# Two normalised 3x3 convolutions with routed experts, sign weights and residuals

A Trainium2 kernel in raw Bass, and a series of changes to it. Each change is traced through the code, then its result is given.

The kernel takes 16 images of 128 channels on 32 by 32 planes through two layers. The first layer normalises each image by group, mixes four expert kernels with routing weights and convolves: image 0 tap by tap into `pd`, the later images through six transform points per tile of four rows in `pb`, `pa` and `pe_`. The second layer normalises again, splits the plane into `hi` and `lo` parts and convolves them with the signs of `w_sign` in `pc`, or for the last image in `pb`, `pa`, `pe_` and `pd`. PE runs the convolutions and the small group-statistic matmuls, ACT forms means, squares, routing weights and SiLU, DVE mixes kernels and does the transforms, and Pool and SP take powers, residuals and loads. Each engine runs one straight program, and hand-counted semaphores order the programs against each other.

## The inputs

The reference program's inputs, by name, type and shape:

~~~text
x: float32 [16, 128, 32, 32]
L0_conv_w_route: float32 [4, 128]
L0_conv_b_route: float32 [4]
L0_conv_w_experts: float32 [4, 128, 128, 3, 3]
L0_conv_bn_gamma: float32 [128]
L0_conv_bn_beta: float32 [128]
L0_conv_bn_mean: float32 [128]
L0_conv_bn_var: float32 [128]
L1_conv_W: float32 [128, 128, 3, 3]
~~~

## The kernel

This version passes the check below. Parts that the changes do not touch are left out, as marked.

~~~python
from contextlib import ExitStack
import numpy as np
import concourse.bass as bass
from concourse import mybir
F32 = mybir.dt.float32
F16 = mybir.dt.float16
I32 = mybir.dt.int32
ALU = mybir.AluOpType
ACT = mybir.ActivationFunctionType
B, C, H, W = 16, 128, 32, 32
E, K = 4, 3
HW = H * W
GSIZE = 4
PH = H + 2
KCO = K * C
BANK = 512
GN_EPS = 1e-5
BN_EPS = 1e-5
ACT_SCALE = 256.0
TILES, TROWS = H // 4, 4
POINTS = 6
M1, M2, P1, P2, P0, PINF = range(POINTS)
INVERSE_SCALE = -1.0 / 6.0
K_ZERO, K_INF = -1.5, -6.0
P1_SUM = 6.0
G0, G2, G1 = 0, 1, 2
KX_ORDER = (1, 0, 2)
KX_PLACE = {kx: n for n, kx in enumerate(KX_ORDER)}
DIRECT_PARTS = ((G1, 0, 1), (G1, 1, 3), (G0, 0, 3), (G2, 0, 3))
SLOT_ROW = {G0: 0, G1: 1, G2: 2}
TAP_ORDER = (4, 3, 5, 1, 0, 2, 7, 6, 8)
MID, IN = 0, 1
LAG = 3
CHAINS = B + LAG
LATE = 1
LAST_TILES = 6
LAST_ROWS = LAST_TILES * TROWS
LAST_REST = H - LAST_ROWS + 1
LAST_SCALE = 64.0
RING = 3
QUARTERS = 4
WARM = (40, 8, 15, 26)
FIRST_MIX = tuple((p, x) for p in range(4) for x in (1, 2, 3))
P_GAMMA, P_BETA, P_MEAN, P_VAR, P_WROUTE, P_BROUTE, P_COLS = 0, 1, 2, 3, 4, 8, 12
def build(nc, x, w_experts, w_sign, params, out):
# ... lines 46 to 49 left out
    with ExitStack() as ctx:
        def sb(name, shape, dt=F32):
            return ctx.enter_context(nc.sbuf_tensor(name, shape, dt))
        def psum(name, shape):
            return ctx.enter_context(nc.psum_tensor(name, shape, F32))
        def sem(name):
            return ctx.enter_context(nc.semaphore(name))
        X = sb("X", [C, B, PH, W])
        we = sb("we", [C, K, K, E, C])
        U = [sb(f"U{p}", [C, K, KCO]) for p in range(RING)]
        UM = [sb(f"UM{p}", [C, 4, KCO]) for p in range(2)]
# ... lines 61 to 64 left out
        V = [sb(f"V{p}", [C, TILES, POINTS, W]) for p in range(2)]
# ... lines 66 to 220 left out
        ND = 1
        DVE_RESIDUAL = (0, B - 1)
        def img(i):
            return X[:, i, 1:1 + H, :].rearrange("p h w -> p (h w)")
        def quarter(q):
            n = HW // QUARTERS
            return img(0)[:, q * n:(q + 1) * n]
        def flat(ap):
            return ap.rearrange("p a b -> p (a b)")
        def flat3(ap):
            return ap.rearrange("p t k w -> p (t k w)")
        def wait(eng, s, n):
            if n > 0:
                eng.wait_ge(s, n)
        def rank(t):
            return max(t - ND, 0)
        def mixes_before(t):
            return len(DIRECT_PARTS) * (E - 1) * min(t, ND) + (E - 1) * rank(t)
        def firsts_before(t):
            return len(DIRECT_PARTS) * min(t, ND) + rank(t)
        def kernel_part(u, part):
            slot, a, b = DIRECT_PARTS[part]
            return u[:, slot, a * C:b * C].rearrange("p (k n) -> p k n", k=b - a)
# ... lines 244 to 246 left out
        def expert(e):
            return we[:].rearrange("p g k e n -> p (g k) e n")[:, :, e, :]
        def nine(u):
            return u[:].rearrange("p g (k n) -> p (g k) n", k=K)
        def tap_weights(row, kx):
            return row[:, KX_PLACE[kx] * C:(KX_PLACE[kx] + 1) * C]
        def direct_bank(i):
            return (pc, pd)[i + 2 - ND]
        def cols(c):
            return (IN if c < LAG else MID), (2 if c < B else 1)
        def small_bank(c):
            return pc[:, c - 1, :] if c in (1, 2) else ps[:]
        def in_one(c):
            return LAG <= c < CHAINS - 1
        def nm(c, k):
            return stats[:, c, k:k + 1]
        def spread(c, k):
            return stats[:, c, 3 - k:4 - k]
        def gstats(c, a, b, step=1):
            return small_bank(c)[:, 256 + 4 * c + a:256 + 4 * c + b:step]
        def gnm(c, k):
            return gstats(c, k, k + 1)
        def gvar(c, k):
            return gstats(c, 3 - k, 4 - k)
        def gnm_chain(c):
            return c + 1 if c < LAG else LAG + 1
        def logits(c):
            return flat3(pa[:])[:, 0:E] if c == 0 else small_bank(c)[:, 128 + E * c:128 + E * (c + 1)]
        def dma_added_before(i):
            return sum(1 for j in range(i % 2, i, 2) if j not in DVE_RESIDUAL)
        def h_before(i):
            return sum(1 for j in DVE_RESIDUAL if j < i)
# ... lines 279 to 285 left out
        def silus(i):
            return i + 1 + (i == B - 1)
        def his(i):
            return i + 2
        def plane(part, i):
            return part[i % 2][:, 0:HW].rearrange("p (h w) -> p h w", w=W)
# ... lines 292 to 297 left out
        def columns_to(c):
            return sum(cols(k)[1] - cols(k)[0] for k in range(1, c + 1))
        def mixed_to(part, x):
            return FIRST_MIX.index((part, x)) + 1
        def reach(k, first, last, size):
            return max(first, 1 - k), min(last, size + 1 - k)
# ... lines 304 to 306 left out
            def load(i):
                sp.dma_start(img(i), x_v[i, :, :]).then_inc(x_loaded[i], 16)
# ... lines 309 to 335 left out
        def _(pool):
# ... lines 337 to 363 left out
            g.tensor_tensor(bn_rs[:], bn_ve[:], nhalf[:, 0:1], ALU.pow).then_inc(bn_rs_ready, 1)
            for c in range(LAG):
                power(c)
            for t in range(ND):
                if t not in DVE_RESIDUAL:
                    residual(t)
            for t in range(1, B + 1):
                power(t + LAG - 1)
                if 0 <= t - 2 < B - LATE:
                    add_output(t - 2)
                if ND <= t < B and t not in DVE_RESIDUAL:
                    residual(t)
        @block.tensor
        def _(pe):
            mm_ = nc.tensor.matmul
            def warm(products):
                for n in range(products):
                    mm_(pd[:, 0, 0:C], ones16[:], ones16[:], start=True, stop=True)
            def first_group_mean():
                pe.wait_ge(agg_ready, 1)
                mm_(gnm(0, IN), gneg[:], agg[0][:, 0:1], start=True, stop=True).then_inc(gnm_ready, 1)
            def wait_bank(c):
                if c > 2:
                    wait(pe, nbias_mid_ready, c - LAG)
                    pe.wait_ge(nbias_in_ready, 1)
                    pe.wait_ge(centre_ready, 2 * (min(c, B) - 1))
                    pe.wait_ge(dev_ready, min(c, B) - 1)
                    pe.wait_ge(th_ready, min(c, B))
            def group_mean(c):
                k = cols(c)[0]
                if k == IN:
                    pe.wait_ge(nm_in_ready, c + 1)
                else:
                    pe.wait_ge(nm_mid_ready, c - LAG + 1)
                wait_bank(c)
                mm_(gnm(c, k), gmat[:], nm(c, k), start=True, stop=True).then_inc(gnm_ready, 1)
            def group_var(c):
                k = cols(c)[0]
                if c == 0:
                    pe.wait_ge(first_spread_ready, 1)
                else:
                    pe.wait_ge(spread_ready, columns_to(c))
                    if c < LAG:
                        pe.wait_ge(centre_ready, 2 * c)
                data = first_spread_col[:] if c == 0 else spread(c, k)
                mm_(gvar(c, k), gmat[:], data, start=True, stop=True).then_inc(gvar_ready, 1)
            def group_stats(c):
                if c < B:
                    pe.wait_ge(nm_in_ready, c + 1)
                pe.wait_ge(nm_mid_ready, c - LAG + 1)
                pe.wait_ge(spread_ready, columns_to(c))
                wait_bank(c)
                step = 1 if c < B else 3
                mm_(gstats(c, 0, 4, step), gmat[:], stats[:, c, 0:4:step], start=True, stop=True).then_inc(gvar_ready, 1)
            def route_logits(i):
                pe.wait_ge(pooled_ready, i + 1)
                mm_(logits(i), ones[:], pooled[:, i, :], start=True, stop=True).then_inc(logits_ready, 1)
            def direct_part(i, part, half, some=slice(None)):
                slot, a, b = DIRECT_PARTS[part]
                taps = KX_ORDER[a:b]
                ky = SLOT_ROW[slot]
                last = part == len(DIRECT_PARTS) - 1
                if half == 0:
                    pe.wait_ge(xn_top_ready, 1)
                else:
                    pe.wait_ge(xn_ready, 1)
                pe.wait_ge(mixed, mixed_to(part, E - 1))
                r0, r1 = reach(ky, half * (H // 2), (half + 1) * (H // 2), H)
                rows = direct_bank(i)[:, half, :].rearrange("p (h w) -> p h w", w=W)
                for kx in taps[some]:
                    c0, c1 = reach(kx, 0, W, W)
                    mm = mm_(rows[:, r0 - half * (H // 2):r1 - half * (H // 2), c0:c1],
                             tap_weights(U[i % RING][:, slot, :], kx),
                             xn[:, r0 + ky:r1 + ky, c0 + kx - 1:c1 + kx - 1],
                             start=(part == 0), stop=(last and kx == taps[-1]))
                if last and kx == taps[-1]:
                    mm.then_inc(direct_ready, 1)
            def point(t, bank, j, k, weights):
                for n, kx in enumerate(KX_ORDER):
                    c0, c1 = reach(kx, 0, W, W)
                    mm = mm_(bank[:, :, j, c0:c1], tap_weights(weights, kx),
                             V[t % 2][:, :, k, c0 + kx - 1:c1 + kx - 1], start=(n == 0), stop=(n == K - 1))
                return mm
            def minus_points(t):
                r = rank(t)
                pe.wait_ge(v_ready, 5 * r + 2)
                wait(pe, minus_ready, r)
                for j, k in enumerate((M1, M2)):
                    pe.wait_ge(kernel_ready, 4 * r + k + 1)
                    mm = point(t, pb, j, k, UM[t % 2][:, k, :])
                mm.then_inc(m_ready, 1)
            def plus_points(t):
                r = rank(t)
                pe.wait_ge(v_ready, 5 * r + 4)
                wait(pe, sums_ready, 2 * r)
                for j, k in enumerate((P1, P2)):
                    pe.wait_ge(kernel_ready, 4 * r + k + 1)
                    mm = point(t, pa, j, k, UM[t % 2][:, k, :])
                mm.then_inc(m_ready, 1)
            def end_points(t):
                r = rank(t)
                pe.wait_ge(v_ready, 5 * r + 5)
                wait(pe, y_ready, 4 * r)
                for j, (k, slot) in enumerate(((P0, G0), (PINF, G2))):
                    mm = point(t, pe_, j, k, U[t % RING][:, slot, :])
                mm.then_inc(m_ready, 1)
            def product(i, part, tap, first, last):
                ky, kx = tap // K, tap % K
                r0, r1 = reach(ky, first // W, last // W, H)
                c0, c1 = reach(kx, 0, W, W)
                rows = pc[:, first // BANK, 0:last - first].rearrange("p (h w) -> p h w", w=W)
                mm = mm_(rows[:, r0 - first // W:r1 - first // W, c0:c1], ws[:, tap * C:(tap + 1) * C],
                         plane((hi, lo)[part], i)[:, r0 + ky - 1:r1 + ky - 1, c0 + kx - 1:c1 + kx - 1],
                         start=(part == 0 and tap == TAP_ORDER[0]), stop=(part == 1 and tap == TAP_ORDER[-1]))
                if part == 1 and tap == TAP_ORDER[-1]:
                    mm.then_inc(conv_ready, 1)
            def sign_half(i, part, half, taps=TAP_ORDER):
                if part == 0:
                    pe.wait_ge(hi_ready, 1 if i == half == 0 else his(i))
                    if half == 0:
                        wait(pe, evacuated, min(i, B - LATE))
                else:
                    pe.wait_ge(lo_ready, i + 1)
                for tap in taps:
                    product(i, part, tap, half * BANK, (half + 1) * BANK)
            def last_pair(part, n):
                r = rank(B)
                bank, points = ((pb, (M1, M2)), (pa, (P1, P2)), (pe_, (P0, PINF)))[n]
                if part == 0:
                    pe.wait_ge(last_hi_ready, n + 1)
# ... lines 494 to 500 left out
                else:
                    pe.wait_ge(last_lo_ready, n + 1)
                for j, k in enumerate(points):
                    weights = ws[:, (k - P0) * 2 * KCO:((k - P0) * 2 + 1) * KCO] if k >= P0 else wpoint[:, k, :]
                    for m, kx in enumerate(KX_ORDER):
                        c0, c1 = reach(kx, 0, W, W)
                        mm = mm_(bank[:, 0:LAST_TILES, j, c0:c1], weights[:, kx * C:(kx + 1) * C],
                                 last_points((hi, lo)[part])[:, :, k, c0 + kx - 1:c1 + kx - 1],
                                 start=(part == j == m == 0), stop=(part == j == 1 and m == K - 1))
                if part == 1:
                    mm.then_inc(last_m_ready, 1)
            def last_residual():
                pe.wait_ge(silu_ready, 1)
# ... lines 514 to 516 left out
            def last_direct(part):
                (pe.wait_ge(last_hi_ready, 4) if part == 0 else pe.wait_ge(last_lo_ready, 4))
                rows = pd[:, 0, 0:(H - LAST_ROWS) * W].rearrange("p (h w) -> p h w", w=W)
                for tap in TAP_ORDER:
                    ky, kx = tap // K, tap % K
                    r0, r1 = reach(ky, LAST_ROWS, H, H)
                    c0, c1 = reach(kx, 0, W, W)
                    first = r0 + ky - 1 - (LAST_ROWS - 1)
                    mm = mm_(rows[:, r0 - LAST_ROWS:r1 - LAST_ROWS, c0:c1], ws[:, tap * C:(tap + 1) * C],
                             last_rest((hi, lo)[part])[:, first:first + r1 - r0, c0 + kx - 1:c1 + kx - 1],
                             start=False, stop=(part == 1 and tap == TAP_ORDER[-1]))
                if part == 1:
                    mm.then_inc(last_m_ready, 1)
            def sign_conv_last():
                for n in range(2):
                    last_pair(0, n)
                    last_pair(1, n)
                last_direct(0)
                last_direct(1)
                last_pair(0, 2)
                last_pair(1, 2)
            pe.wait_ge(zeroed, 2)
            warm(WARM[0])
            pe.wait_ge(zeroed, 3)
            pe.wait_ge(gmat_ready, 2)
            first_group_mean()
            warm(WARM[1])
            group_var(0)
            warm(WARM[2])
            route_logits(0)
            warm(WARM[3])
            direct_part(0, 0, 0)
            direct_part(0, 0, 1)
            direct_part(0, 1, 0, slice(0, 1))
            group_mean(1)
            direct_part(0, 1, 0, slice(1, 2))
            direct_part(0, 1, 1, slice(0, 1))
            group_var(1)
            direct_part(0, 1, 1, slice(1, 2))
            direct_part(0, 2, 0, slice(0, 1))
            route_logits(1)
            direct_part(0, 2, 0, slice(1, 3))
            group_mean(2)
            direct_part(0, 2, 1)
            direct_part(0, 3, 0, slice(0, 1))
            group_var(2)
            direct_part(0, 3, 0, slice(1, 3))
            direct_part(0, 3, 1, slice(0, 1))
            route_logits(2)
            direct_part(0, 3, 1, slice(1, 3))
            for t in range(1, B + 1):
                c = t + LAG - 1
                if t < B:
                    minus_points(t)
                    if t > 1:
                        group_stats(c)
                        sign_half(t - 2, 1, 1, TAP_ORDER[-1:])
                    plus_points(t)
                    if t == 1:
                        group_stats(c)
                    end_points(t)
                if t == 1:
                    pe.wait_ge(ws_ready, 1)
                if t == B:
                    sign_conv_last()
                elif t == B - 1:
                    sign_half(t - 1, 0, 0)
                    sign_half(t - 1, 0, 1, TAP_ORDER[:5])
                    group_mean(c + 1)
                    sign_half(t - 1, 0, 1, TAP_ORDER[5:])
                    sign_half(t - 1, 1, 0, TAP_ORDER[:5])
                    last_residual()
                    group_var(c + 1)
                    sign_half(t - 1, 1, 0, TAP_ORDER[5:])
                    sign_half(t - 1, 1, 1)
                else:
                    sign_half(t - 1, 0, 0)
                    sign_half(t - 1, 0, 1)
                    if c < B:
# ... lines 596 to 599 left out
        def _(act):
            activation = nc.scalar.activation
            def mean_in(i):
                act.wait_ge(x_loaded[i], 16)
                wait(act, nm_in_ready, i)
                activation(junk["mean"][:], img(i), ACT.Identity, scale=-1.0 / HW,
                           accum_out=nm(i, IN)).then_inc(nm_in_ready, 1)
            def var_in(i):
                act.wait_ge(nm_in_ready, i + 1)
                wait(act, var_in_ready, i)
                activation(junk["var"][:], img(i), ACT.Square, bias=nm(i, IN),
                           accum_out=var[:, i, IN:IN + 1]).then_inc(var_in_ready, 1)
            def mean_mid(i):
                c = i + LAG
                act.wait_ge(silu_ready, silus(i))
                activation(nm(c, MID), ysum[:, i:i + 1], ACT.Identity, bias=nm(i, IN),
                           scale=-1.0 / HW).then_inc(nm_mid_ready, 1)
            def var_mid(i):
                c = i + LAG
                wait_h(act, i)
                act.wait_ge(nm_mid_ready, i + 1)
                wait(act, var_mid_ready, i)
                activation(junk["mid"][:], img(i), ACT.Square, bias=nm(c, MID),
                           accum_out=var[:, c, MID:MID + 1]).then_inc(var_mid_ready, 1)
# ... lines 624 to 651 left out
            def squares(c):
                a, b = cols(c)
                if not in_one(c):
                    act.wait_ge(gnm_ready, gnm_chain(c))
                if c == CHAINS - 1:
                    act.wait_ge(last_gm_ready, 1)
                if b > IN:
                    act.wait_ge(nm_in_ready, c + 1)
                if a == MID:
                    act.wait_ge(nm_mid_ready, c - LAG + 1)
                if in_one(c):
                    act.wait_ge(base_ready, 1)
                    activation(dev2[:, c, a:b], stats[:, c, a:b], ACT.Square, bias=base[:, 0:1]).then_inc(dev2_ready, 1)
                else:
                    activation(dev2[:, c, a:b], gnm(c, a), ACT.Square, bias=nm(c, a),
                               scale=-1.0).then_inc(dev2_ready, 1)
            def add_variance(c, k):
                act.wait_ge(dev2_ready, c)
                if k == IN:
                    act.wait_ge(var_in_ready, c + 1)
                else:
                    act.wait_ge(var_mid_ready, c - LAG + 1)
                activation(spread(c, k), dev2[:, c, k:k + 1], ACT.Identity, bias=var[:, c, k:k + 1],
                           scale=float(HW)).then_inc(spread_ready, 1)
# ... lines 676 to 680 left out
            def deviations(c):
                squares(c)
                deviation(c)
                add_variance(c, IN)
            def variance(c):
                k = cols(c)[0]
                last = c == CHAINS - 1
                act.wait_ge(gvar_ready, c + 1)
                activation(ve[:, c, k:k + 1], gvar(c, k), ACT.Identity, bias=epsilon[:, last:last + 1],
                           scale=1.0 / (HW * (LAST_SCALE if last else ACT_SCALE) ** 2)).then_inc(ve_ready, 1)
            def variances(c):
                a, b = cols(c)
                act.wait_ge(gvar_ready, c + 1)
                activation(gdev2[:, c, a:b], gstats(c, a, b), ACT.Square, bias=base[:, 0:1]).then_inc(gdev2_ready, 1)
                act.wait_ge(gdev2_ready, c - LAG + 1)
                activation(less[:, c, a:b], gdev2[:, c, a:b], ACT.Identity, bias=epsilon[:, 0:1],
                           scale=-1.0 / ACT_SCALE ** 2).then_inc(less_ready, 1)
                act.wait_ge(less_ready, c - LAG + 1)
                for k in range(a, b):
                    op = activation(ve[:, c, k:k + 1], gvar(c, k), ACT.Identity, bias=less[:, c, k:k + 1],
                                    scale=1.0 / (HW * ACT_SCALE ** 2))
                op.then_inc(ve_ready, 1)
            def bias(c, k):
                act.wait_ge(rstd_ready, c + 1)
                activation(nbias[:, c, k:k + 1], gnm(c, k), ACT.Copy,
                           scale=rstd[:, c, k:k + 1]).then_inc((nbias_mid_ready, nbias_in_ready)[k], 1)
            def pooled_plane(i):
                act.wait_ge(dev_ready, i)
                act.wait_ge(rstd_ready, i + 1)
                activation(zr[:, i:i + 1], dev[:, i:i + 1], ACT.Copy, scale=rstd[:, i, IN:IN + 1]) \
                    .then_inc(zr_ready, 1)
            def centring(i):
                if in_one(i):
                    act.wait_ge(gvar_ready, i + 1)
                else:
                    act.wait_ge(gnm_ready, gnm_chain(i))
                for n, factor in enumerate((1.0, P1_SUM)):
                    activation(centre[:, i, n:n + 1], gnm(i, IN), ACT.Copy, scale=-factor).then_inc(centre_ready, 1)
            def pads(i):
                act.wait_ge(centre_ready, 2 * i)
                activation(X[:, i, 0:PH:PH - 1, :], ones[:, 0:2 * W].rearrange("p (a w) -> p a w", a=2), ACT.Copy,
                           scale=centre[:, i, 0:1]).then_inc(pads_ready, 1)
            def normalise_rows(i, first, last):
                act.wait_ge(nbias_in_ready, i + 1)
                activation(xn[:, 1 + first:1 + last, :],
                           img(i).rearrange("p (h w) -> p h w", h=H)[:, first:last, :], ACT.Identity,
                           bias=nbias[:, i, IN:IN + 1], scale=rstd[:, i, IN:IN + 1]).then_inc(xn_ready, 1)
            def routing(i):
                act.wait_ge(logits_ready, i + 1)
                activation(th[:, i, :], logits(i), ACT.Tanh, scale=0.5).then_inc(th_ready, 1)
                act.wait_ge(th_ready, i + 1)
                if i < ND:
                    activation(route[:, i, :], th[:, i, :], ACT.Copy, bias=0.5, scale=0.5).then_inc(route_ready, 1)
                else:
                    act.wait_ge(rstd_ready, i + 1)
                    activation(route[:, i, :], th[:, i, :], ACT.Identity, bias=rstd[:, i, IN:IN + 1],
                               scale=rstd[:, i, IN:IN + 1]).then_inc(route_ready, 1)
            def mix(i):
                act.wait_ge(route_ready, i + 1)
                if i - RING >= ND:
                    act.wait_ge(m_ready, 3 * (rank(i - RING) + 1))
                elif i - RING >= 0:
                    act.wait_ge(direct_ready, 2 * (i - RING + 1))
                for part in range(len(DIRECT_PARTS)):
                    act.wait_ge(we_loaded[part], 16)
                activation(nine(U[i % RING]), expert(0), ACT.Copy,
                           scale=route[:, i, 0:1]).then_inc(mix_first, 1)
            def mix_first_part(i, part):
                act.wait_ge(route_ready, i + 1)
                act.wait_ge(we_loaded[part], 16)
                activation(kernel_part(U[i % RING], part), expert_part(0, part), ACT.Copy,
                           scale=route[:, i, 0:1]).then_inc(mix_first, 1)
            def sign_weights():
                act.wait_ge(ws_loaded, 16)
                activation(ws[:], ws_raw[:], ACT.Sign).then_inc(ws_ready, 1)
            def copy_minus(t):
                r = rank(t)
                act.wait_ge(m_ready, 3 * r + 1)
                wait(act, sums_ready, 2 * r)
                activation(minus[:], flat3(pb[:]), ACT.Copy).then_inc(minus_ready, 1)
            def silu(i):
                if i == 0:
                    act.wait_ge(bn_ready, 5)
                if i < ND:
                    act.wait_ge(direct_ready, 2 * (i + 1))
                    activation(flat3(y[i % 2][:]), flat(direct_bank(i)[:]), ACT.Silu, bias=bn_shift[:, 0:1],
                               scale=bn_direct[:, 0:1], accum_out=ysum[:, i:i + 1]).then_inc(silu_ready, 1)
                elif i < B - 1:
                    act.wait_ge(y_ready, 4 * (rank(i) + 1))
                    activation(flat3(y[i % 2][:]), flat3(y[i % 2][:]), ACT.Silu, bias=bn_shift[:, 0:1],
                               scale=bn_tiles[:, 0:1], accum_out=ysum[:, i:i + 1]).then_inc(silu_ready, 1)
                else:
                    for half in range(2):
                        act.wait_ge(y_ready, 4 * rank(i) + 4 + 2 * half)
                        part = flat3(y[i % 2][:, half * (TILES // 2):(half + 1) * (TILES // 2), :, :])
                        activation(part, part, ACT.Silu, bias=bn_shift[:, 0:1], scale=bn_tiles[:, 0:1],
                                   accum_out=(ysum[:, i:i + 1], last_ysum[:])[half]).then_inc(silu_ready, 1)
            def split_hi(i):
                c = i + LAG
                act.wait_ge(nbias_mid_ready, i + 1)
                if i >= 2:
# ... lines 782 to 786 left out
            def split_hn(i):
                c = i + LAG
                wait(act, lo_ready, i)
                activation(hn[:], img(i), ACT.Identity, bias=nbias[:, c, MID:MID + 1],
                           scale=rstd[:, c, MID:MID + 1]).then_inc(hn_ready, 1)
            def last_hi():
                c = CHAINS - 1
                act.wait_ge(rstd_ready, c + 1)
                act.wait_ge(conv_ready, 2 * (B - 2))
                for n, k in enumerate((M1, P1, P0)):
                    act.wait_ge(last_v_ready, (2, 4, 5)[n])
                    activation(last_points(hi)[:, :, k:k + 2, :], V[0][:, 0:LAST_TILES, k:k + 2, :], ACT.Copy,
# ... lines 799 to 812 left out
            def evacuate(i):
                act.wait_ge(conv_ready, 2 * (i + 1))
                if i >= 2:
                    act.wait_ge(out_added[i % 2], 16 * (i // 2))
                activation(ev[i % 2][:], flat(pc[:]), ACT.Copy, scale=1.0 / ACT_SCALE).then_inc(evacuated, 1)
            for q in (1, 3):
                act.dma_start(quarter(q), x_quarters[0, q, :, :]).then_inc(x_quarter_loaded[q], 16)
            act.wait_ge(zeroed, 1)
            activation(warm_out[:], nhalf[:, 0:1], ACT.Silu)
            act.wait_ge(zeroed, 6)
            bias(0, IN)
            routing(0)
            mix_first_part(0, 0)
            normalise_rows(0, H // 2 + 1, H)
            mix_first_part(0, 1)
            mean_in(1)
            mix_first_part(0, 2)
            var_in(1)
            deviations(1)
            centring(1)
            mix_first_part(0, 3)
            pads(1)
            variance(1)
            pooled_plane(1)
            mean_in(2)
            routing(1)
            mix(1)
            var_in(2)
            deviations(2)
            centring(2)
            mean_in(3)
            pads(2)
            variance(2)
            pooled_plane(2)
            var_in(3)
            routing(2)
            mix(2)
            silu(0)
            mean_mid(0)
            squares(LAG)
            add_variance(LAG, IN)
            sign_weights()
            var_mid(0)
            add_variance(LAG, MID)
            copy_minus(1)
            for t in range(1, B):
                c = t + LAG - 1
                if t > 1:
                    var_mid(t - 1)
                    add_variance(c, MID)
                variances(c)
                if t > 1:
                    copy_minus(t)
                    evacuate(t - 2)
                deviation(c)
                if c < B:
                    centring(c)
                    pads(c)
                bias(c, MID)
                split_hi(t - 1)
                if c < B:
                    pooled_plane(c)
                split_hn(t - 1)
                if t == 1:
# ... lines 877 to 882 left out
                if c + 1 < B:
                    mean_in(c + 1)
                if c + 1 < B:
                    var_in(c + 1)
                if c + 1 < CHAINS - 1:
                    squares(c + 1)
                if c + 1 < B:
                    add_variance(c + 1, IN)
                if c < B:
                    routing(c)
                    mix(c)
            last_mean()
            last_variance()
            variance(CHAINS - 1)
            last_hi()
            evacuate(B - 2)
# ... lines 899 to 901 left out
        def _(dve):
# ... lines 903 to 943 left out
            def first_spread():
                dve.wait_ge(gnm_ready, 1)
                v.tensor_scalar(first_d[:], gnm(0, IN), agg[0][:, 0:1], None, ALU.add) \
                 .then_inc(first_d_ready, 1)
# ... lines 948 to 955 left out
            def first_variance():
                dve.wait_ge(gvar_ready, 1)
                v.tensor_scalar(ve[:, 0, IN:IN + 1], gvar(0, IN), 1.0 / ACT_SCALE ** 2,
                                GN_EPS / ACT_SCALE ** 2, ALU.mult, ALU.add).then_inc(first_ve_ready, 1)
# ... lines 960 to 971 left out
            def pool_routes(c):
                if c < B:
                    dve.wait_ge(zr_ready, c)
                    v.scalar_tensor_tensor(out=pooled[:, c, :], in0=wroute[:], scalar=zr[:, c:c + 1], in1=bshare[:],
                                           op0=ALU.mult, op1=ALU.add).then_inc(pooled_ready, 1)
            def mix_part(part, e):
# ... lines 978 to 982 left out
                v.scalar_tensor_tensor(out=u, in0=expert_part(e, part), scalar=route[:, 0, e:e + 1],
                                       in1=u, op0=ALU.mult, op1=ALU.add).then_inc(mixed, 1)
            def mix(i, e):
                if i < ND or i >= B:
                    return
                if e == 1:
                    dve.wait_ge(mix_first, firsts_before(i) + 1)
                else:
                    dve.wait_ge(mixed, mixes_before(i) + e - 1)
                v.scalar_tensor_tensor(out=nine(U[i % RING]), in0=expert(e), scalar=route[:, i, e:e + 1],
                                       in1=nine(U[i % RING]), op0=ALU.mult, op1=ALU.add).then_inc(mixed, 1)
# ... lines 994 to 1001 left out
            def kernel_rows(i, sign):
# ... lines 1003 to 1007 left out
                v.tensor_tensor(um[:, first, :], even[:, 0, :], u[:, G1, :], ALU.subtract if sign < 0 else ALU.add) \
                 .then_inc(kernel_ready, 1)
                dve.wait_ge(even_ready, 2 * r + 2)
                v.scalar_tensor_tensor(out=um[:, first + 1, :], in0=u[:, G1, :], scalar=2.0 * sign,
                                       in1=even[:, 1, :], op0=ALU.mult, op1=ALU.add).then_inc(kernel_ready, 1)
            def all_rows(i):
                if i < ND or i >= B:
# ... lines 1015 to 1026 left out
            def transform_minus(i):
                if i < ND or i >= B:
                    return
                r, vi = rank(i), V[i % 2]
                dve.wait_ge(e_ready, r + 1)
                v.tensor_tensor(vi[:, :, M1, :], e_rows[:, :, 2, :], e_rows[:, :, 1, :], ALU.subtract) \
                 .then_inc(v_ready, 1)
                dve.wait_ge(f_ready, r + 1)
                v.scalar_tensor_tensor(out=vi[:, :, M2, :], in0=f_rows[:, :, 0, :], scalar=-2.0,
                                       in1=f_rows[:, :, 1, :], op0=ALU.mult, op1=ALU.add).then_inc(v_ready, 1)
            def transform_plus(i):
                if i < ND or i >= B:
                    return
                vi = V[i % 2]
                v.scalar_tensor_tensor(out=vi[:, :, P1, :], in0=e_rows[:, :, 2, :], scalar=centre[:, i, 1:2],
                                       in1=e_rows[:, :, 1, :], op0=ALU.add, op1=ALU.add).then_inc(v_ready, 1)
                v.scalar_tensor_tensor(out=vi[:, :, P2, :], in0=f_rows[:, :, 0, :], scalar=2.0,
                                       in1=f_rows[:, :, 1, :], op0=ALU.mult, op1=ALU.add).then_inc(v_ready, 1)
            def transform_ends(i):
                if i < ND or i >= B:
                    return
                vi = V[i % 2]
                er = e_rows[:].rearrange("p t k w -> p t (k w)")
                v.tensor_tensor(vi[:].rearrange("p t k w -> p t (k w)")[:, :, P0 * W:(PINF + 1) * W],
                                er[:, :, 2 * W:4 * W], er[:, :, 0:2 * W], ALU.subtract).then_inc(v_ready, 1)
            def inverse_sums(t):
                r = rank(t)
                dve.wait_ge(minus_ready, r + 1)
                dve.wait_ge(m_ready, 3 * r + 2)
                v.tensor_tensor(flat3(sums[:]), flat3(pa[:]), minus[:], ALU.add).then_inc(sums_ready, 1)
                v.tensor_tensor(flat3(diffs[:]), flat3(pa[:]), minus[:], ALU.subtract).then_inc(sums_ready, 1)
            def inverse_inner(t):
                r, yt = rank(t), y[t % 2]
                dve.wait_ge(sums_ready, 2 * r + 1)
                v.scalar_tensor_tensor(out=outer[:, :, 0, :], in0=sums[:, :, 1, :], scalar=-0.25, in1=sums[:, :, 0, :],
                                       op0=ALU.mult, op1=ALU.add).then_inc(outer_ready, 1)
                dve.wait_ge(sums_ready, 2 * r + 2)
                v.scalar_tensor_tensor(out=outer[:, :, 1, :], in0=diffs[:, :, 1, :], scalar=-2.0,
                                       in1=diffs[:, :, 0, :], op0=ALU.mult, op1=ALU.add).then_inc(outer_ready, 1)
                if t >= 2:
                    if t - 2 in DVE_RESIDUAL:
                        dve.wait_ge(h_ready, h_before(t - 2) + 1)
                    else:
                        dve.wait_ge(added[t % 2], 16 * (dma_added_before(t - 2) + 1))
                v.scalar_tensor_tensor(out=yt[:, :, 1, :], in0=diffs[:, :, 1, :], scalar=-0.5, in1=diffs[:, :, 0, :],
                                       op0=ALU.mult, op1=ALU.add).then_inc(y_ready, 1)
                v.tensor_tensor(yt[:, :, 2, :], sums[:, :, 0, :], sums[:, :, 1, :], ALU.subtract).then_inc(y_ready, 1)
            def inverse_outer(t):
                r, yt = rank(t), y[t % 2]
                dve.wait_ge(outer_ready, 2 * r + 2)
                dve.wait_ge(m_ready, 3 * r + 3)
                for a, b in ((0, TILES // 2), (TILES // 2, TILES)) if t == B - 1 else ((0, TILES),):
                    for k, row, scale in ((0, 0, K_ZERO), (1, 3, K_INF)):
                        v.scalar_tensor_tensor(out=yt[:, a:b, row, :], in0=pe_[:, a:b, k, :], scalar=scale,
                                               in1=outer[:, a:b, k, :], op0=ALU.mult, op1=ALU.add) \
                         .then_inc(y_ready, 1)
# ... lines 1083 to 1092 left out
            def low_part(i):
                dve.wait_ge(hn_ready, i + 1)
                dve.wait_ge(hi_ready, his(i))
                if i >= 2:
                    dve.wait_ge(conv_ready, 2 * (i - 1))
                v.tensor_tensor(lo[i % 2][:, 0:HW], hn[:], hi[i % 2][:, 0:HW], ALU.subtract).then_inc(lo_ready, 1)
# ... lines 1099 to 1114 left out
            def centre_last():
                i, c = B - 1, CHAINS - 1
                dve.wait_ge(gnm_ready, gnm_chain(c))
                v.tensor_scalar(last_gm[:], gnm(c, MID), 1.0, None, ALU.mult).then_inc(last_gm_ready, 1)
                dve.wait_ge(last_gm_ready, 1)
# ... lines 1120 to 1131 left out
            def last_transform():
                er, fr, vi = e_rows[:, 0:LAST_TILES], f_rows[:, 0:LAST_TILES], V[0][:, 0:LAST_TILES]
                dve.wait_ge(last_e_ready, 1)
                dve.wait_ge(last_f_ready, 1)
                for k, op, scale in ((M1, ALU.subtract, -2.0), (P1, ALU.add, 2.0)):
                    v.tensor_tensor(vi[:, :, k, :], er[:, :, 2, :], er[:, :, 1, :], op).then_inc(last_v_ready, 1)
                    v.scalar_tensor_tensor(out=vi[:, :, k + 1, :], in0=fr[:, :, 0, :], scalar=scale,
# ... lines 1139 to 1142 left out
            def last_low_parts():
                c = CHAINS - 1
                dve.wait_ge(rstd_ready, c + 1)
                dve.wait_ge(sign_points_ready, 4)
                for n, k in enumerate((M1, P1, P0)):
                    dve.wait_ge(last_hi_ready, n + 1)
                    dve.wait_ge(last_v_ready, (2, 4, 5)[n])
# ... lines 1150 to 1156 left out
            def last_inverse():
                n, scale = LAST_TILES * 2 * W, INVERSE_SCALE / LAST_SCALE
                dve.wait_ge(last_minus_ready, 1)
                dve.wait_ge(last_m_ready, 2)
                v.tensor_tensor(flat3(sums[:])[:, 0:n], flat3(pa[:])[:, 0:n], minus[:, 0:n], ALU.add) \
                 .then_inc(last_sums_ready, 1)
                v.tensor_tensor(flat3(diffs[:])[:, 0:n], flat3(pa[:])[:, 0:n], minus[:, 0:n], ALU.subtract) \
                 .then_inc(last_sums_ready, 1)
                sm, df, yt = sums[:, 0:LAST_TILES], diffs[:, 0:LAST_TILES], y[0][:, 0:LAST_TILES]
# ... lines 1166 to 1216 left out
            transform_ends(1)
            mix(1, 1)
            mix(1, 2)
            pool_routes(2)
            mix(1, 3)
            even_rows(1)
            kernel_rows(1, -1)
            kernel_rows(1, 1)
            for t in range(1, B):
                if t == B - 1:
                    sign_points()
                all_rows(t + 1)
                if t == 1:
                    residual(0)
                inner_rows(t + 1)
                transform_minus(t + 1)
                transform_plus(t + 1)
                transform_ends(t + 1)
                if t > 1:
                    mix(t + 1, 1)
                inverse_sums(t)
                inverse_inner(t)
                inverse_outer(t)
                if t == 1:
                    mix(t + 1, 1)
                pool_routes(t + LAG - 1)
                low_part(t - 1)
                mix(t + 1, 2)
                mix(t + 1, 3)
                even_rows(t + 1)
                kernel_rows(t + 1, -1)
                kernel_rows(t + 1, 1)
            residual_last()
            centre_last()
            last_rows_of_points()
            last_transform()
            last_low_parts()
            last_inverse()
            last_outputs()
def kernel(x, L0_conv_w_route, L0_conv_b_route, L0_conv_w_experts, L0_conv_bn_gamma, L0_conv_bn_beta,
           L0_conv_bn_mean, L0_conv_bn_var, L1_conv_W):
    import concourse.bacc as bacc
    from concourse.bass_utils import run_bass_kernel_spmd
# ... lines 1260 to 1262 left out
    arrays = {
        "x": lay(x),
        "w_experts": lay(np.transpose(np.asarray(L0_conv_w_experts), (2, 3, 4, 0, 1))[:, :, list(KX_ORDER)]),
        "w_sign": lay(np.transpose(np.asarray(L1_conv_W), (1, 2, 3, 0))),
        "params": lay(np.concatenate(params, axis=1)),
    }
    nc = bacc.Bacc("TRN2", target_bir_lowering=False, num_devices=1)
    args = [nc.dram_tensor(n, a.shape, mybir.dt.from_np(a.dtype), kind="ExternalInput").ap() for n, a in arrays.items()]
    out = nc.dram_tensor("out", (B, C, H, W), F32, kind="ExternalOutput").ap()
# ... lines 1272 to 1275 left out
~~~

## The check

Each version is built for the chip and then run in the instruction-level simulator with its race detector on. The run must end, and the outputs must be finite and agree with the reference within bounds. A version can fail by a data race (a PSUM bank conflict among them), a semaphore race, a deadlock, NaN or inf, wrong values, a read of memory that it has not written, or a refusal by the build. The simulator fills memory that was never written with NaN and refuses most reads of bytes that still belong to an earlier tile.

## Change 1, to the kernel above

~~~diff
--- before.py
+++ after.py
@@ -438,11 +438,12 @@
                              start=(part == 0), stop=(last and kx == taps[-1]))
                 if last and kx == taps[-1]:
                     mm.then_inc(direct_ready, 1)
-            def point(t, bank, j, k, weights):
-                for n, kx in enumerate(KX_ORDER):
+            def point(t, bank, j, k, weights, taps=KX_ORDER):
+                for kx in taps:
                     c0, c1 = reach(kx, 0, W, W)
                     mm = mm_(bank[:, :, j, c0:c1], tap_weights(weights, kx),
-                             V[t % 2][:, :, k, c0 + kx - 1:c1 + kx - 1], start=(n == 0), stop=(n == K - 1))
+                             V[t % 2][:, :, k, c0 + kx - 1:c1 + kx - 1], start=(kx == KX_ORDER[0]),
+                             stop=(kx == KX_ORDER[-1]))
                 return mm
             def minus_points(t):
                 r = rank(t)
@@ -452,14 +453,15 @@
                     pe.wait_ge(kernel_ready, 4 * r + k + 1)
                     mm = point(t, pb, j, k, UM[t % 2][:, k, :])
                 mm.then_inc(m_ready, 1)
-            def plus_points(t):
+            def plus_point(t, j, taps=KX_ORDER):
                 r = rank(t)
+                k = (P1, P2)[j]
                 pe.wait_ge(v_ready, 5 * r + 4)
                 wait(pe, sums_ready, 2 * r)
-                for j, k in enumerate((P1, P2)):
-                    pe.wait_ge(kernel_ready, 4 * r + k + 1)
-                    mm = point(t, pa, j, k, UM[t % 2][:, k, :])
-                mm.then_inc(m_ready, 1)
+                pe.wait_ge(kernel_ready, 4 * r + k + 1)
+                mm = point(t, pa, j, k, UM[t % 2][:, k, :], taps)
+                if j == 1 and taps[-1] == KX_ORDER[-1]:
+                    mm.then_inc(m_ready, 1)
             def end_points(t):
                 r = rank(t)
                 pe.wait_ge(v_ready, 5 * r + 5)
@@ -550,20 +552,19 @@
             direct_part(0, 1, 0, slice(0, 1))
             group_mean(1)
             direct_part(0, 1, 0, slice(1, 2))
-            direct_part(0, 1, 1, slice(0, 1))
             group_var(1)
-            direct_part(0, 1, 1, slice(1, 2))
+            direct_part(0, 1, 1)
             direct_part(0, 2, 0, slice(0, 1))
             route_logits(1)
+            group_mean(2)
             direct_part(0, 2, 0, slice(1, 3))
-            group_mean(2)
-            direct_part(0, 2, 1)
-            direct_part(0, 3, 0, slice(0, 1))
+            direct_part(0, 2, 1, slice(0, 1))
             group_var(2)
-            direct_part(0, 3, 0, slice(1, 3))
-            direct_part(0, 3, 1, slice(0, 1))
+            direct_part(0, 2, 1, slice(1, 3))
+            direct_part(0, 3, 0, slice(0, 2))
             route_logits(2)
-            direct_part(0, 3, 1, slice(1, 3))
+            direct_part(0, 3, 0, slice(2, 3))
+            direct_part(0, 3, 1)
             for t in range(1, B + 1):
                 c = t + LAG - 1
                 if t < B:
@@ -571,9 +572,11 @@
                     if t > 1:
                         group_stats(c)
                         sign_half(t - 2, 1, 1, TAP_ORDER[-1:])
-                    plus_points(t)
+                    plus_point(t, 0)
+                    plus_point(t, 1, KX_ORDER[:1])
                     if t == 1:
                         group_stats(c)
+                    plus_point(t, 1, KX_ORDER[1:])
                     end_points(t)
                 if t == 1:
                     pe.wait_ge(ws_ready, 1)
@@ -829,29 +832,29 @@
             mix_first_part(0, 2)
             var_in(1)
             deviations(1)
+            mix_first_part(0, 3)
+            variance(1)
             centring(1)
-            mix_first_part(0, 3)
             pads(1)
-            variance(1)
+            mean_in(2)
             pooled_plane(1)
-            mean_in(2)
+            var_in(2)
             routing(1)
             mix(1)
-            var_in(2)
             deviations(2)
             centring(2)
+            variance(2)
+            pads(2)
             mean_in(3)
-            pads(2)
-            variance(2)
             pooled_plane(2)
             var_in(3)
             routing(2)
             mix(2)
+            sign_weights()
             silu(0)
             mean_mid(0)
             squares(LAG)
             add_variance(LAG, IN)
-            sign_weights()
             var_mid(0)
             add_variance(LAG, MID)
             copy_minus(1)
@@ -1232,13 +1235,10 @@
                 transform_minus(t + 1)
                 transform_plus(t + 1)
                 transform_ends(t + 1)
-                if t > 1:
-                    mix(t + 1, 1)
+                mix(t + 1, 1)
                 inverse_sums(t)
                 inverse_inner(t)
                 inverse_outer(t)
-                if t == 1:
-                    mix(t + 1, 1)
                 pool_routes(t + LAG - 1)
                 low_part(t - 1)
                 mix(t + 1, 2)
~~~

The change splits plus_points into plus_point with a tap range, places group_stats(LAG) between taps, and reorders calls on three engines, with variance ahead of centring for image 1. Two things are to be checked: whether pa keeps its partial sums across group_stats, and whether the centre_ready and gvar_ready waits of group_var, variance and centring can all be met in the new order.

In `point`, `start=(kx == KX_ORDER[0])` holds for kx = 1 alone, whose columns run from 0 to 32, so that tap writes all of j = 1 and the other two add to it. The `group_stats(LAG)` placed between them writes `gstats(3, 0, 4, 1)`, and `small_bank(3)` is `ps[:]`. `pa` holds TILES * 2 * W = 512 floats, a full 2 KiB bank. By the Trainium skill's page "PSUM — Partial Sum Buffer" a starting matmul clears bits only in its own output's bank, so the sums in `pa` survive.

After `deviations(1)`, ACT now runs `mix_first_part(0, 3)`, `variance(1)`, `centring(1)`. `variance(1)` waits for `gvar_ready` 2. `group_var(0)` gave 1; the second increment belongs to `group_var(1)`.

That call has its `spread_ready` 1 from `deviations(1)`, but also takes `pe.wait_ge(centre_ready, 2 * c)`, which is 2. `centre_ready` is 0, and `centring(1)` sits behind the parked `variance(1)`. PE waits for ACT and ACT for PE. Image 2 keeps `centring(2)` first, so the circle is image 1's.

Verdict: it deadlocks.

Result: the version deadlocked.

~~~text
DeadlockException: Deadlock detected!
simulate(): machine quiescent with 17 timeline(s) still parked — deadlock:
  Core 0: PE waits for ACT, ACT waits for PE.
  Core 0: PE is stuck at I-363 (Matmult, kernel.py:409): centre_ready (Sem164) is 0 and must be >= 2. ACT I-1805 (Activation, kernel.py:721) would add 1, but comes 1 instruction after I-1803, where ACT is stuck; 29 more instructions would add t
~~~

## Change 2, to the kernel above

~~~diff
--- before.py
+++ after.py
@@ -547,15 +547,14 @@
             warm(WARM[3])
             direct_part(0, 0, 0)
             direct_part(0, 0, 1)
-            direct_part(0, 1, 0, slice(0, 1))
+            direct_part(0, 1, 0)
             group_mean(1)
-            direct_part(0, 1, 0, slice(1, 2))
             direct_part(0, 1, 1, slice(0, 1))
             group_var(1)
             direct_part(0, 1, 1, slice(1, 2))
-            direct_part(0, 2, 0, slice(0, 1))
+            direct_part(0, 2, 0, slice(0, 2))
             route_logits(1)
-            direct_part(0, 2, 0, slice(1, 3))
+            direct_part(0, 2, 0, slice(2, 3))
             group_mean(2)
             direct_part(0, 2, 1)
             direct_part(0, 3, 0, slice(0, 1))
@@ -710,10 +709,7 @@
                 activation(zr[:, i:i + 1], dev[:, i:i + 1], ACT.Copy, scale=rstd[:, i, IN:IN + 1]) \
                     .then_inc(zr_ready, 1)
             def centring(i):
-                if in_one(i):
-                    act.wait_ge(gvar_ready, i + 1)
-                else:
-                    act.wait_ge(gnm_ready, gnm_chain(i))
+                act.wait_ge(gvar_ready, i + 1)
                 for n, factor in enumerate((1.0, P1_SUM)):
                     activation(centre[:, i, n:n + 1], gnm(i, IN), ACT.Copy, scale=-factor).then_inc(centre_ready, 1)
             def pads(i):
@@ -829,21 +825,21 @@
             mix_first_part(0, 2)
             var_in(1)
             deviations(1)
+            mix_first_part(0, 3)
+            variance(1)
             centring(1)
-            mix_first_part(0, 3)
+            pooled_plane(1)
             pads(1)
-            variance(1)
-            pooled_plane(1)
             mean_in(2)
             routing(1)
             mix(1)
             var_in(2)
             deviations(2)
+            mean_in(3)
+            variance(2)
             centring(2)
-            mean_in(3)
+            pooled_plane(2)
             pads(2)
-            variance(2)
-            pooled_plane(2)
             var_in(3)
             routing(2)
             mix(2)
~~~

The change makes centring always wait on gvar_ready, moves centring(1) and centring(2) after variance of the same image, and shifts some direct_part taps around group_mean(1) and route_logits(1). Two things are to be checked: whether group_var's centre_ready wait and centring's gvar_ready wait can both be met, and whether the direct_part slices issue every tap into pd exactly once.

`group_var(1)` is untouched. With c = 1 below LAG it waits for `spread_ready` 1 and then `pe.wait_ge(centre_ready, 2 * c)`, 2, before its matmul adds to `gvar_ready`. `centre_ready` comes from the two activations of `centring(1)`, which now stand behind `act.wait_ge(gvar_ready, i + 1)`, also 2. `group_var(0)` has supplied only 1, so each call needs the other's increment first.

ACT meets this one call earlier. After `deviations(1)`, which lifts `spread_ready` to 1, come `mix_first_part(0, 3)` and `variance(1)`, whose `act.wait_ge(gvar_ready, c + 1)` stands at 1 of 2. `centring(1)` is queued behind it, so `centre_ready` stays 0 and PE parks at `group_var(1)` with 0 of 2. The new wait inside `centring` closes the same circle by itself; `variance(1)` stops ACT first because it stands ahead.

The slices are complete: part 0 has one tap, part 1 two, parts 2 and 3 three each, so 9 per half reach `pd` once. The kernel still cannot end.

Verdict: it deadlocks.

Result: the version deadlocked.

~~~text
DeadlockException: Deadlock detected!
simulate(): machine quiescent with 16 timeline(s) still parked — deadlock:
  Core 0: ACT waits for PE, PE waits for ACT.
  Core 0: ACT is stuck at I-1730 (Activation, kernel.py:688): gvar_ready (Sem149) is 1 and must be >= 2. PE I-364 (Matmult, kernel.py:409) would add 1, but PE is stuck at it; 17 more instructions would add to it.
  Core 0: PE is stuck at I-364 (Matmult, kernel.py:409): centre_ready (Sem164) is 0 and must be >= 2. ACT I-1732 (Activation, kernel.py:714) would add 1, but comes 1 instruction after I-1730, whe
~~~

## Change 3, to the kernel above

~~~diff
--- before.py
+++ after.py
@@ -403,8 +403,6 @@
                     pe.wait_ge(first_spread_ready, 1)
                 else:
                     pe.wait_ge(spread_ready, columns_to(c))
-                    if c < LAG:
-                        pe.wait_ge(centre_ready, 2 * c)
                 data = first_spread_col[:] if c == 0 else spread(c, k)
                 mm_(gvar(c, k), gmat[:], data, start=True, stop=True).then_inc(gvar_ready, 1)
             def group_stats(c):
@@ -550,20 +548,19 @@
             direct_part(0, 1, 0, slice(0, 1))
             group_mean(1)
             direct_part(0, 1, 0, slice(1, 2))
-            direct_part(0, 1, 1, slice(0, 1))
             group_var(1)
-            direct_part(0, 1, 1, slice(1, 2))
+            direct_part(0, 1, 1)
             direct_part(0, 2, 0, slice(0, 1))
             route_logits(1)
+            group_mean(2)
             direct_part(0, 2, 0, slice(1, 3))
-            group_mean(2)
-            direct_part(0, 2, 1)
-            direct_part(0, 3, 0, slice(0, 1))
+            direct_part(0, 2, 1, slice(0, 1))
             group_var(2)
-            direct_part(0, 3, 0, slice(1, 3))
-            direct_part(0, 3, 1, slice(0, 1))
+            direct_part(0, 2, 1, slice(1, 3))
+            direct_part(0, 3, 0, slice(0, 2))
             route_logits(2)
-            direct_part(0, 3, 1, slice(1, 3))
+            direct_part(0, 3, 0, slice(2, 3))
+            direct_part(0, 3, 1)
             for t in range(1, B + 1):
                 c = t + LAG - 1
                 if t < B:
@@ -710,10 +707,7 @@
                 activation(zr[:, i:i + 1], dev[:, i:i + 1], ACT.Copy, scale=rstd[:, i, IN:IN + 1]) \
                     .then_inc(zr_ready, 1)
             def centring(i):
-                if in_one(i):
-                    act.wait_ge(gvar_ready, i + 1)
-                else:
-                    act.wait_ge(gnm_ready, gnm_chain(i))
+                act.wait_ge(gvar_ready, i + 1)
                 for n, factor in enumerate((1.0, P1_SUM)):
                     activation(centre[:, i, n:n + 1], gnm(i, IN), ACT.Copy, scale=-factor).then_inc(centre_ready, 1)
             def pads(i):
@@ -829,21 +823,21 @@
             mix_first_part(0, 2)
             var_in(1)
             deviations(1)
+            mix_first_part(0, 3)
+            variance(1)
             centring(1)
-            mix_first_part(0, 3)
+            pooled_plane(1)
             pads(1)
-            variance(1)
-            pooled_plane(1)
             mean_in(2)
             routing(1)
             mix(1)
             var_in(2)
             deviations(2)
+            mean_in(3)
+            variance(2)
             centring(2)
-            mean_in(3)
+            pooled_plane(2)
             pads(2)
-            variance(2)
-            pooled_plane(2)
             var_in(3)
             routing(2)
             mix(2)
~~~

The change drops group_var's centre_ready wait, makes centring wait on gvar_ready, reorders early scalar calls, and moves group_mean(2), group_var and route_logits(2) among the direct_part calls. Two things are to be checked: whether the new tensor and scalar orders leave every wait reachable, and whether centring's reads of gnm are ordered against route_logits and group_var writing the same pc bank.

PE's small matmuls run in the order `group_mean(1)`, `group_var(1)`, `route_logits(1)`, `group_mean(2)`, `group_var(2)`, `route_logits(2)`. On ACT, `deviations(1)` takes `gnm_ready` 2 and gives `spread_ready` 1; `group_var(1)` then makes `gvar_ready` 2 for `variance(1)` and `centring(1)`. `pooled_plane(1)` feeds `route_logits(1)`, and `mean_in(2)`, ahead of `routing(1)`, gives `group_mean(2)` its `nm_in_ready` 3. `deviations(2)` gives `spread_ready` 2, `group_var(2)` makes `gvar_ready` 3, and `pooled_plane(2)` feeds `route_logits(2)` before `routing(2)`. Parts 2 and 3 want `mixed` 9 and 12; `mix_first_part(0, 3)` precedes `variance(1)`. Every wait leads to an earlier call.

`small_bank(1)` is `pc[:, 0, :]` and `small_bank(2)` is `pc[:, 1, :]`. `centring(1)` reads only after `group_var(1)`'s own increment. `route_logits(1)` waits for `pooled_ready` 2, behind `zr_ready` 1 from `pooled_plane(1)`, queued after both `centring(1)` activations on ACT, a strict FIFO in the Trainium skill's page "PSUM — Partial Sum Buffer". Image 2 uses 3, 3 and 2. The moved `group_mean(2)` writes the other bank, so centring's reads are ordered.

Verdict: it passes the check.

Result: the version passed the check.
